# A change to a kernel

A Trainium2 kernel in raw Bass. Each change is traced through the code before it is run; then its result is given, and at the end why.

## The inputs

From the reference program:

~~~python
kernel_name = 'mk_conv_preact_d4_conv_nchw64_2818c5'
~~~

The reference program's inputs, by name, type and shape:

~~~text
x: float32 [8, 64, 96, 96]
L0_conv_W_qkv: float32 [384, 64]
L0_conv_W_out: float32 [64, 128]
L0_conv_b_out: float32 [64]
L0_conv_gamma: float32 [64]
L0_conv_beta: float32 [64]
L1_conv_W_off: float32 [128, 64, 3, 3]
L1_conv_W_conv: float32 [64, 64, 3, 3]
L1_conv_b_conv: float32 [64]
L2_conv_weight: float32 [64, 64, 3, 3]
L2_conv_bias: float32 [64]
L3_conv_weight: float32 [64, 64, 3, 3]
L3_conv_bias: float32 [64]
L3_conv_cm_weight: float32 [27, 72, 3, 3]
L3_conv_cm_bias: float32 [27]
~~~

## The kernel

This version passes the check below. Parts that the changes do not touch are left out, as marked.

~~~python
from contextlib import ExitStack
import concourse.bass as bass
from concourse import mybir
ALU = mybir.AluOpType
ACT = mybir.ActivationFunctionType
AX = mybir.AxisListType
F32 = mybir.dt.float32
I32 = mybir.dt.int32
C = 64
HW = 96
TOK = HW * HW
PAD1 = HW + 2
PAD2 = HW + 4
CHUNK = 1024
NCHUNK = TOK // CHUNK
TILES = TOK // 128
ROWS = 4
RT = HW // ROWS
PAIRS = RT // 2
RN = ROWS * HW
KK = 9
R = 2
DROWS = 8
DN = DROWS * HW
STEP_W = HW + 2 * R - 1
GROUPS = TILES // 2
STEPS = 4
# ... lines 28 to 34 stand in the diff
DIRECTIONS = ((0, 1), (1, -1), (1, 0), (1, 1))
PLANE = 20 * 512
CUT = 80
PIECES = PAD2 * PAD2 // CUT
PARTS = 4
CREDIT = 8
EPS = 1e-5
G_NORM = NCHUNK
G_TAPS = (G_NORM + 1, G_NORM + 1 + 6)
G_CONV = (G_TAPS[1] + 6, G_TAPS[1] + 10)
# ... lines 45 to 56 left out
class Chain:
    def __init__(self, engine, sem):
        self.engine, self.sem, self.count, self.before = engine, sem, 0, None
    def after(self):
        if self.before is not None:
            self.engine.wait_ge(*self.before)
            self.before = None
        return self.engine
    def own(self, instruction):
        instruction.then_inc(self.sem, 1)
        self.count += 1
        self.before = (self.sem, self.count)
        return self.before
    def named(self, instruction, sem, value):
        instruction.then_inc(sem, 1)
        self.before = (sem, value)
        return self.before
# ... lines 74 to 76 left out
    def restart(self):
        if self.before is not None:
            self.after()
            self.engine.sem_inc(self.sem, 1)
        if self.count:
            self.engine.sem_clear(self.sem)
        self.count = 0
def build(nc, x, Wqkv, Wout, b_out, gamma, beta, Woff, Wconv, b_conv, W2, b2, W3, b3, Wcm, bcm, out):
# ... lines 85 to 88 left out
    with ExitStack() as ctx:
        def sb(name, shape, dt=F32):
            return ctx.enter_context(nc.sbuf_tensor(name, shape, dt))
        def dram(name, shape):
            return nc.dram_tensor(name, shape, F32, kind="Internal").ap()
        def sem(name):
            s = ctx.enter_context(nc.semaphore(name))
            sems.append(s)
            return s
# ... lines 98 to 101 left out
        meta_dram = dram("indices_and_weights", (NP * 128, GROUPS * META))
# ... lines 103 to 105 left out
        R2 = sb("region2", [128, PAD1 * PAD1])
        T = sb("work", [128, 12 * DN + (DROWS + 2 * R) * STEP_W])
        ident = sb("ident", [128, 128])
# ... lines 109 to 114 left out
        wv = sb("wv", [128, C])
        wout = sb("wout", [128, C])
        woff = sb("woff", [128, 2, KK, 128])
        wconv = sb("wconv", [128, KK, 128])
        w2 = sb("w2", [96, 128])
# ... lines 120 to 132 left out
        at_bd = sb("at_bd", [128, 128])
        m_bd = sb("m_bd", [128, 2, 128])
        t1_sb = sb("t1_sb", [128, 2, C])
        sumq = sb("sumq", [128, 4])
        nmq = sb("nmq", [128, 2])
        kst = sb("kst", [128, 2, 64])
        zero = sb("zero", [128, 512])
        taps = sb("taps", [128, 2 * R + 2])
        first_row = sb("first_row", [128, 1])
        carry = sb("carry", [HW, 2, C])
        tabst = sb("tabst", [HW, 2, 2, 5, C])
# ... lines 144 to 150 stand in the diff
        ob = sb("ob", [128, GN])
        ps = ctx.enter_context(nc.psum_tensor("ps", [128, 8, 512], F32))
        setup_dma, setup_pool, setup_v, setup_pe, setup_a = map(sem, ("setup_dma", "setup_pool", "setup_v", "setup_pe", "setup_a"))
        dve_own, act_own = sem("dve_own"), sem("act_own")
        x_loaded = sem("x_loaded")
        gn_in, gn_avg, gn_var, gn_sd, gn_ready = map(sem, ("gn_in", "gn_avg", "gn_var", "gn_sd", "gn_ready"))
        staged, k_mm, k_sub, k_exp, k_norm, q_mm, q_max, q_exp, q_tr, q_cp = map(sem, (
            "staged", "k_mm", "k_sub", "k_exp", "k_norm", "q_mm", "q_max", "q_exp", "q_tr", "q_cp"))
        m_mm, m_cp, t1_mm, t1_cp, at_mm, at_cp, y_mm, y_cp = map(sem, (
            "m_mm", "m_cp", "t1_mm", "t1_cp", "at_mm", "at_cp", "y_mm", "y_cp"))
        y_scaled, x1_ready, x1_stored, xn1_ready = map(sem, ("y_scaled", "x1_ready", "x1_stored", "xn1_ready"))
        off_mm, off_read, clipped, parts_x, hats_y, hat_used, u_max, max_tr, deformed = map(sem, (
            "off_mm", "off_read", "clipped", "parts_x", "hats_y", "hat_used", "u_max", "max_tr", "deformed"))
        x1_back, conv_mm, conv_added = map(sem, ("x1_back", "conv_mm", "conv_added"))
        xn2_ready, c2_sum, c2_copied, c2_mm, c2_added = map(sem, ("xn2_ready", "c2_sum", "c2_copied", "c2_mm", "c2_added"))
        x3_stored, xn3_ready = sem("x3_stored"), sem("xn3_ready")
        n_copied, n_squared, n_tr, tab_cp, borders, cst_zeroed = map(sem, (
            "n_copied", "n_squared", "n_tr", "tab_cp", "borders", "cst_zeroed"))
        dots_loaded, norm_floor, norm_root, cos_made, cos_stored = map(sem, (
            "dots_loaded", "norm_floor", "norm_root", "cos_made", "cos_stored"))
        tab_put = (sem("tab_put0"), sem("tab_put1"))
        cos_put = (sem("cos_put0"), sem("cos_put1"))
        prods, cos_mm, cos_cp = map(sem, ("prods", "cos_mm", "cos_cp"))
        cs_loaded = (sem("cs_loaded0"), sem("cs_loaded1"))
        om_mm, om_cp, om_tr, om_tcp = map(sem, ("om_mm", "om_cp", "om_tr", "om_tcp"))
        sig_in, mask_made, meta_made, meta_put = map(sem, ("sig_in", "mask_made", "meta_made", "meta_put"))
# ... lines 177 to 183 stand in the diff
        pad2_1 = R1[:, :].rearrange("p (h w) -> p h w", w=PAD2)
        pad1_2 = R2[:, :].rearrange("p (h w) -> p h w", w=PAD1)
        xs = [T[:, i * CHUNK:(i + 1) * CHUNK] for i in range(2)]
        ek = [T[:, (2 + 2 * i) * CHUNK:(4 + 2 * i) * CHUNK] for i in range(2)]
        eq = T[:, 6 * CHUNK:8 * CHUNK]
        eqT = T[:, 8 * CHUNK:10 * CHUNK]
        u_, v_ = T[:, 0:DN], T[:, DN:2 * DN]
        cx = T[:, 2 * DN:6 * DN].rearrange("p (b n) -> p b n", b=4)
        hy = T[:, 6 * DN:8 * DN].rearrange("p (b n) -> p b n", b=2)
# ... lines 193 to 205 left out
        meta_all = R1[:, 7 * M:7 * M + GROUPS * META]
# ... lines 207 to 209 left out
        def setup():
# ... lines 211 to 221 left out
            s_offt = R2[:, 0:1152].rearrange("p (k i c) -> p k i c", k=KK, i=2)
            s_convt = R2[0:C, 1152:2304].rearrange("p (k i c) -> p k i c", k=KK, i=2)
            iy = R2[:, 3000:3000 + TILES]
            fy = R2[:, 3100:3100 + TILES]
            gy = R2[:, 3200:3200 + TILES]
            ty = R2[:, 3300:3300 + TILES]
            xx = R2[:, 3400:3400 + TILES]
            kyk = R2[:, 3500:3500 + KK]
            kxk = R2[:, 3510:3510 + KK]
# ... lines 231 to 252 left out
            with nc.Block() as block:
# ... lines 254 to 368 left out
                def _(pe):
                    pe.wait_ge(setup_pool, POOL_OPS)
                    pe.wait_ge(setup_v, 2)
                    for q, (src, cols, copies) in enumerate(steps):
# ... lines 373 to 375 left out
                        pe.matmul(ps[0:m, q % 8, 0:cols], src, ident[0:cols, 0:cols], start=True, stop=True).then_inc(setup_pe, 1)
                    pe.wait_ge(setup_v, 2 + len(steps))
                    for i in range(2):
                        mm = pe.matmul(ps[0:96, 0, 64 * i:64 * i + 64], w2rep[:, i].rearrange("p r m -> p (r m)"), ident[0:C, 0:C],
                                       start=True, stop=True)
                    mm.then_inc(setup_pe, 1)
# ... lines 382 to 398 left out
        def program(block, p, prepare, sample):
            before = p - 1
            tiles_groups = (1, 1) if sample else (0, 0)
            scale, shift = small[:, 0:1], small[:, 1:2]
# ... lines 403 to 406 left out
            c_out, c_gamma, c_beta, c_conv, c_b2, c_b3 = (chan[:, j:j + 1] for j in range(6))
# ... lines 408 to 421 left out
            def _(sp):
                def load_meta(g, slot):
                    sp.dma_start(metas[:, slot, :], meta_before[:, bass.ds(g * META, META)]).then_inc(meta_loaded[slot], 16)
                def load_res(g):
                    sp.dma_start(res[:, :], x3_before[:, bass.ds(g * GN, GN)]).then_inc(res_loaded, 16)
                def store_out(g):
                    sp.wait_ge(group_added, g + 2)
                    sp.dma_start(out_before[:, bass.ds(g * GN, GN)], ob[:, :]).then_inc(out_stored, 16)
                def group(g, e, last=False):
                    load_res(g)
                    if not last:
                        sp.wait_ge(weighted, g * STEPS + CREDIT)
# ... lines 434 to 453 left out
                def put_tile(t, e):
                    sp.wait_ge(cos_cp, t + 3)
                    for i in range(3):
                        planes = dotd[4 * i:4 * i + 4] if i < 2 else dotd[8:10]
                        of = cs[e][i:128:32] if i < 2 else cs[e][2:4]
                        sp.dma_start(planes[:, bass.ds(t * ROWS + 2, ROWS), 2:2 + HW], rows(of)).then_inc(cos_put[e], 16)
# ... lines 460 to 465 left out
                for t in range(RT):
                    put_tile(t, t % 2)
                    g = G_COSINES + t // 12
                    if sample and t % 12 == 2:
# ... lines 470 to 472 left out
                        sp.wait_ge(weighted, g * STEPS + CREDIT)
# ... lines 474 to 504 left out
                for h in range(PARTS):
                    g = G_OFFSETS + h
                    for u in range(PAIRS // PARTS):
                        q = h * (PAIRS // PARTS) + u
                        load_cosines(q, q % 2)
                        if sample and u == 0:
# ... lines 511 to 513 left out
                            if g + 1 < GROUPS:
                                sp.wait_ge(weighted, g * STEPS + CREDIT)
# ... lines 516 to 528 left out
            def _(pool):
                if not sample:
                    return
                with pool.Fori(0, GROUPS // 2) as j:
                    for e in range(2):
                        idx = metas[:, e, 0:STEPS * KK].bitcast(I32)
                        pool.wait_ge(meta_loaded[e], j * 16 + 16)
                        for s in range(STEPS):
                            pool.wait_ge(weighted, j * (2 * STEPS) + (e * STEPS + s + 1 - NG + CREDIT))
                            pool.sem_inc(gather_may_start, 1)
                            for k in range(KK):
                                pool.indirect_dma_start(
                                    out=G[:, s % NG, k, :], out_offset=None, in_=table,
                                    in_offset=bass.IndirectOffsetOnAxis(ap=idx[:, s * KK + k:s * KK + k + 1], axis=0),
                                ).then_inc(gathered[s % NG], 16)
            @block.vector
            def _(v):
                ch = Chain(v, dve_own)
                def group_norm(q, tiles, eps, affine=False):
                    ch.own(ch.after().bn_aggr(mv, bst[:, 0:tiles, :].rearrange("p t s -> p (t s)")))
                    ch.own(ch.after().tensor_tensor(tmp1, mv[:, 0:1], mv[:, 0:1], ALU.mult))
# ... lines 550 to 553 left out
                    ch.own(ch.after().tensor_tensor(tmp1, gm[:, 0:1], gm[:, 0:1], ALU.mult))
# ... lines 555 to 557 left out
                    ch.own(ch.after().reciprocal(scale, sd))
                    if affine:
                        ch.own(ch.after().tensor_tensor(scale, scale, c_gamma, ALU.mult))
                    ch.own(ch.after().scalar_tensor_tensor(out=shift, in0=gm[:, 0:1], scalar=-1.0, in1=scale, op0=ALU.mult, op1=ALU.mult))
# ... lines 562 to 565 left out
                def normalize_lower(out, in_, ready):
                    ch.own(ch.after().tensor_scalar(out[:, HW // 2:, :], in_[:, HW // 2:, :], scale, shift, ALU.mult, ALU.add))
# ... lines 568 to 573 left out
                    ch.own(ch.after().memset(view[:, border:side - border, side - border:side], 0.0))
                def weigh(g, slot, s, sum_on_pe):
                    b = s % NG
                    v.wait_ge(gathered[b], g * (KK * 16 * STEPS // NG) + KK * 16 * (s // NG + 1))
                    Gs = G[:, b].rearrange("p k (q c) -> p (k q) c", c=C)
                    Gq = G[:, b].rearrange("p k (q c) -> p q k c", c=C)
                    w = metas[:, slot, STEPS * KK + s * 4 * KK:STEPS * KK + (s + 1) * 4 * KK] if isinstance(slot, int) else \
                        metas[:].rearrange("p e m -> p (e m)")[:, bass.ds(slot * META + (STEPS * KK + s * 4 * KK), 4 * KK)]
                    if sum_on_pe:
                        v.wait_ge(transposed, g * STEPS + (s + 2))
# ... lines 584 to 596 stand in the diff
                        ins = ch.after().tensor_tensor(V[:, s % 2].rearrange("p (k c) -> p k c", c=C), G2[:, :, 0:C], G2[:, :, C:2 * C], ALU.add)
                    ch.named(ins, weighted, g * STEPS + (s + 1 + CREDIT))
                def finish(g):
                    v.wait_ge(proj_done, g * 2 + 4)
                    v.wait_ge(res_loaded, g * 16 + 16)
                    v.wait_ge(out_stored, g * 16 + 16)
                    ch.named(ch.after().scalar_tensor_tensor(out=ob[:, :], in0=ps[:, 7, 0:GN], scalar=c_b3, in1=res[:, :], op0=ALU.add, op1=ALU.add),
                              group_added, g + 2)
                def steps_of(g, slot, steps, sum_on_pe=True):
                    if sample:
                        for s in steps:
                            if s is None:
                                finish(g)
                            else:
                                weigh(g, slot, s, sum_on_pe)
                for s_, count in ((y_cp, 1), (off_read, 1), (hat_used, 2), (conv_added, 2), (c2_copied, 4), (c2_added, 4),
# ... lines 613 to 617 left out
                if not prepare:
                    with v.Fori(0, GROUPS) as g:
                        steps_of(g, g % 2, (0, 1, 2, 3, None), False)
                        ch.restart()
# ... lines 622 to 626 left out
                ek4 = [a.rearrange("p (i t d) -> p i t d", i=2, d=32) for a in ek]
                kmax, ksum = (kst[:, q, :].rearrange("p (i t) -> p i t", i=2) for q in range(2))
                wide = lambda a: a.unsqueeze(2).to_broadcast([128, 32, 32])
                def stage(c):
                    if c >= 2:
                        v.wait_ge(y_mm, 2 * (c - 1))
                    ch.named(ch.after().tensor_scalar(xs[c % 2], R1[:, c * CHUNK:(c + 1) * CHUNK], scale, shift, ALU.mult, ALU.add),
                              staged, c + 1)
                def keys(c, i):
                    v.wait_ge(k_mm, c * 2 + (i + 1))
                    kps = ps[:, 2 * i:2 * i + 2, :].rearrange("p b n -> p (b n)").rearrange("p (t d) -> p t d", d=32)
                    ch.own(ch.after().tensor_reduce(kmax[:, i], kps, AX.X, ALU.max))
                    ch.named(ch.after().tensor_tensor(ek4[c % 2][:, i], kps, wide(kmax[:, i]), ALU.subtract), k_sub, c * 2 + (i + 1))
                def normalize_keys(c, i):
                    v.wait_ge(k_exp, c * 2 + (i + 1))
                    ch.own(ch.after().tensor_reduce(ksum[:, i], ek4[c % 2][:, i], AX.X, ALU.add))
                    ch.own(ch.after().reciprocal(kmax[:, i], ksum[:, i]))
                    ch.named(ch.after().tensor_tensor(ek4[c % 2][:, i], ek4[c % 2][:, i], wide(kmax[:, i]), ALU.mult), k_norm, c * 2 + (i + 1))
                def statistics(c):
# ... lines 646 to 680 stand in the diff
                        ins = ch.after().tensor_copy(at_bd[q, q], ps[q, 7, 384:448])
                        if i == 0:
# ... lines 683 to 694 stand in the diff
                group_norm(1, 18, EPS, affine=True)
                for c in range(NCHUNK):
                    v.wait_ge(y_scaled, c + 1)
                    w = slice(c * CHUNK, c * CHUNK + CHUNK)
                    ch.named(ch.after().tensor_tensor(R2[:, w], R2[:, w], R1[:, w], ALU.add), x1_ready, c + 1)
                    for i in range(2):
                        ch.own(ch.after().bn_stats(bst[:, 2 * c + i, :], R2[:, 512 * (2 * c + i):512 * (2 * c + i) + 512]))
                group_norm(2, 18, EPS)
                normalize_lower(pad2_1[:, 2:2 + HW, 2:2 + HW], rows(x_flat2), xn1_ready)
# ... lines 704 to 712 left out
                ch.restart()
                nx_b = neg_y[:, :].unsqueeze(1).to_broadcast([128, DROWS, HW])
                for e in range(2):
                    with v.Fori(0, 6) as j:
# ... lines 717 to 722 left out
                        ny_b = neg_y[:, bass.ds(y0, DROWS)].unsqueeze(2).to_broadcast([128, DROWS, HW])
# ... lines 724 to 727 left out
                        ny4 = neg_y[:, bass.ds(y0, DROWS)].rearrange("p (b r) -> p b r", r=2).unsqueeze(3).to_broadcast([128, 4, 2, HW])
                        nx4 = neg_y[:, :].unsqueeze(1).unsqueeze(1).to_broadcast([128, 4, 2, HW])
# ... lines 730 to 734 left out
                        around = pad2_1[:, bass.ds(y0, DROWS + 2 * R), :]
                        ch.own(v.tensor_tensor(steps_x, around[:, :, 1:], around[:, :, :PAD2 - 1], ALU.subtract))
                        ch.named(ch.after().tensor_reduce(mx, T[:, 0:2 * DN], AX.X, ALU.max, apply_absolute_value=True), u_max, t + 1)
                        place(0)
                        v.wait_ge(max_tr, t + 1)
                        ch.own(ch.after().tensor_reduce(mxrow, ps[0:1, 4, 0:128], AX.X, ALU.max))
                        dst = pad1_2[:, bass.ds(y0 + 1, DROWS), 1:1 + HW]
                        def product(ia, q, to, earlier):
                            if ia == 0:
                                v.wait_ge(parts_x, t * 4 + PART_ORDER.index(q) + 1)
                            return ch.own(ch.at(earlier).tensor_tensor(rows(to), rows(cx[:, q]), steps_x[:, ia:ia + DROWS, q:q + HW], ALU.mult))
# ... lines 746 to 804 left out
                for j in range(4):
                    for e in range(3):
# ... lines 807 to 809 left out
                        for i in range(2):
                            im = slice(64 * i, 64 * i + 64)
                            for h in range(2):
# ... lines 813 to 815 left out
                                ins = ch.after().scalar_tensor_tensor(out=xt, in0=ps[of, 2 * (q % 2) + i, 0:RN], scalar=c_conv[im], in1=xt,
# ... lines 817 to 846 left out
                with v.Fori(0, 2) as j:
                    for e in range(12):
                        t = j * 12 + e
                        v.wait_ge(cos_mm, t + 1)
                        for k, (sy, sx) in enumerate(DIRECTIONS):
                            here = pad1_2[:, bass.ds(t * ROWS + 1, ROWS), 1:1 + HW]
                            there = pad1_2[:, bass.ds(t * ROWS + (1 + sy), ROWS), 1 + sx:1 + sx + HW]
                            ins = v.tensor_tensor(rows(pr[e % 2][:, k]), here, there, ALU.mult)
                        ins.then_inc(prods, 1)
# ... lines 856 to 878 left out
                for h in range(PARTS):
# ... lines 880 to 883 left out
                    half = lambda a: a.rearrange("p (g a) i k -> p g (a i k)", a=2)
                    ch.named(ch.after().tensor_copy(mk, sig[:, :, :, 18:27]), sig_in, h + 1)
                    for z, base, c0 in ((py, by, 0), (px, bx, 1)):
                        for i in range(2):
                            ch.own(ch.after().tensor_tensor(z[:, :, i, :], sig[:, :, i, c0:18:2], base[:, bass.ds(h * PT, PT), :], ALU.add))
                        ch.own(ch.after().tensor_scalar(z, z, -1.0, float(HW), ALU.max, ALU.min))
                    for which, z in enumerate((py, px)):
# ... lines 891 to 895 left out
                        if which == 0:
                            ch.own(ch.after().tensor_scalar(idx, fl, float(TAB_W), first_row[:, :], ALU.mult, ALU.add))
# ... lines 898 to 900 left out
                    ch.own(ch.after().tensor_copy(meta[:, :, 0:STEPS * KK].bitcast(I32), half(idx)))
                    v.wait_ge(mask_made, h + 1)
                    wts = meta[:, :, STEPS * KK:].rearrange("p g (m c) -> p g m c", c=4)
                    ch.own(ch.after().tensor_tensor(q1, px, mk, ALU.mult))
                    ch.own(ch.after().tensor_tensor(q2, mk, q1, ALU.subtract))
                    ch.own(ch.after().tensor_tensor(fl, q1, py, ALU.mult))
                    ch.own(ch.after().tensor_copy(wts[:, :, :, 3], half(fl)))
                    ch.own(ch.after().tensor_tensor(wts[:, :, :, 2], half(q1), half(fl), ALU.subtract))
                    ch.own(ch.after().tensor_tensor(fl, q2, py, ALU.mult))
                    ch.own(ch.after().tensor_copy(wts[:, :, :, 1], half(fl)))
                    ch.named(ch.after().tensor_tensor(wts[:, :, :, 0], half(q2), half(fl), ALU.subtract), meta_made, h + 1)
                    steps_of(h + G_OFFSETS, (h + G_OFFSETS) % 2, (None,))
                    ch.restart()
                ch.own(ch.after().tensor_scalar(first_row[:, :], first_row[:, :], -1.0, float(2 * (TAB_W + 1) + 2 * TAB), ALU.mult, ALU.add))
                ch.after()
            @block.scalar
            def _(act):
                ch = Chain(act, act_own)
                def affine(out, in_):
                    return nc.scalar.activation(out, in_, ACT.Identity, bias=shift, scale=scale)
# ... lines 921 to 925 left out
                def turned(g, s):
                    t2, i = s // 2, s % 2
                    if t2 == 0:
                        act.wait_ge(proj_done, g * 2 + (i + 1))
                    act.wait_ge(transposed, g * STEPS + (s + 3))
                    nc.scalar.copy(VT[:, i, 0:4, 128 * t2:128 * t2 + 128], ps[:, 5, :].rearrange("p (k n) -> p k n", k=4))
                    nc.scalar.copy(VT[0:64, i, 4, 128 * t2:128 * t2 + 128], ps[0:64, 6, 0:128]).then_inc(vt_copied, 1)
                def steps_of(g, steps):
                    if sample:
                        for s in steps:
# ... lines 936 to 962 stand in the diff
                root(0)
                half = lambda a, i: a[:, CHUNK * i:CHUNK * i + CHUNK]
                bank2 = lambda i: ps[:, 2 * i:2 * i + 2, :].rearrange("p b n -> p (b n)")
                def exp_keys(c):
# ... lines 967 to 989 stand in the diff
                    w = slice(c * CHUNK, c * CHUNK + CHUNK)
                    affine(R2[:, w], R2[:, w]).then_inc(y_scaled, 1)
                act.wait_ge(x1_ready, NCHUNK)
                act.dma_start(x1p, x_flat2).then_inc(x1_stored, 16)
                root(2)
                act.wait_ge(gn_ready, 3)
                normalize_upper(pad2_1[:, 2:2 + HW, 2:2 + HW], rows(x_flat2), xn1_ready)
                steps_of(G_NORM, range(STEPS))
                for e in range(2):
                    with act.Fori(0, 6) as j:
# ... lines 1000 to 1004 left out
                        for n, q in enumerate(PART_ORDER):
                            end, sign = (q - R + 1, -1.0) if q >= R else (R - q, 1.0)
                            ch.after()
                            ch.own(nc.scalar.activation(cx[:, q], v_, ACT.Relu, bias=taps[:, R - end:R - end + 1], scale=sign))
                            ch.after()
                            ch.named(nc.scalar.activation(cx[:, q], cx[:, q], ACT.Relu, bias=taps[:, 5:6], scale=-1.0), parts_x, t * 4 + (n + 1))
                        for ia in range(2 * R + 1):
# ... lines 1012 to 1015 left out
                            ch.own(nc.scalar.activation(hy[:, ia % 2], u_, ACT.Abs, bias=taps[:, ia:ia + 1]))
                            ch.after()
                            ch.named(nc.scalar.activation(hy[:, ia % 2], hy[:, ia % 2], ACT.Relu, bias=taps[:, 5:6], scale=-1.0), hats_y, t * 5 + (ia + 1))
                        for at in (3, 4, 5):
                            place(at)
                        ch.restart()
# ... lines 1022 to 1024 left out
                with act.Fori(0, 4) as j:
                    steps_of(j + G_CONV[0], range(STEPS))
# ... lines 1027 to 1029 left out
                with act.Fori(0, 2) as j:
                    for e in range(12):
                        t = j * 12 + e
                        act.wait_ge(c2_sum, t + 1)
                        for r in range(3):
                            p6 = slice(32 * r, 32 * r + 6)
                            ins = nc.scalar.copy(sums[p6, bass.ds(t * ROWS + r, ROWS), :], rows(ps[p6, e % 4, 0:RN]))
                        ins.then_inc(c2_copied, 1)
# ... lines 1038 to 1048 left out
                def feed(t, e):
# ... lines 1050 to 1052 left out
                    nc.scalar.copy(rows(nst[e]), here).then_inc(n_copied, 1)
                    nc.scalar.activation(rows(pr[e][:, 4]), here, ACT.Square).then_inc(n_squared, 1)
                def tabulate(t, e, puts):
                    act.wait_ge(cos_mm, t + 3)
                    act.wait_ge(cos_put[e], puts * 48 + 48)
                    nc.scalar.copy(cs[e], ps[:, e, 0:RN]).then_inc(cos_cp, 1)
# ... lines 1059 to 1062 left out
                    for i in range(2):
                        ins = nc.scalar.copy(tabst[:, e, i, 1:5, :], rows_in[:, i])
# ... lines 1065 to 1078 left out
                nc.scalar.copy(tabst[:, 0, :, 1, :], zero[0:HW, 0:2 * C].rearrange("p (i c) -> p i c", i=2)).then_inc(tab_cp, 1)
                act.wait_ge(norm_floor, 1)
                nc.scalar.activation(norm2, norm2, ACT.Sqrt).then_inc(norm_root, 1)
                def biased(q, e):
                    act.wait_ge(om_mm, q + 3)
                    act.wait_ge(om_tr, q + 1)
                    nc.scalar.activation(omt[e], ps[:, e, 0:RN], ACT.Identity, bias=bcm_sb[:, :]).then_inc(om_cp, 1)
# ... lines 1086 to 1105 left out
            def _(pe):
# ... lines 1107 to 1109 left out
                def project(i):
                    for k in range(5):
                        mm = pe.matmul(ps[64 * i:64 * i + 64, 7, 0:GN], w3[:, k, :], VT[:, i, k, :], start=k == 0, stop=k == 4,
                                       tile_position=(0, 64 * i))
                    mm.then_inc(proj_done, 1)
                def turn(g, s, sum_on_pe):
                    pe.wait_ge(weighted, g * STEPS + (s + 1 + CREDIT))
                    pe.wait_ge(vt_copied, g * STEPS + (s + 1))
                    for m in range(5):
                        out_m = ps[:, 5, 128 * m:128 * m + 128] if m < 4 else ps[0:64, 6, 0:128]
                        if sum_on_pe:
                            for q in range(4):
                                mm = pe.matmul(out_m, W[:, q, 128 * m:min(128 * m + 128, KK * C)], ident[:, :],
                                               start=q == 0, stop=q == 3)
                        else:
                            mm = pe.transpose(out_m, V[:, s % 2, 128 * m:min(128 * m + 128, KK * C)], ident[:, :])
                    mm.then_inc(transposed, 1)
                    if s == STEPS - 1:
                        pe.wait_ge(group_added, g + 1)
                        for i in range(2):
                            pe.wait_ge(vt_copied, g * STEPS + (s + 1 + i))
                            project(i)
                def steps_of(g, steps, sum_on_pe=True):
                    if sample:
                        for s in steps:
                            if s is not None:
                                turn(g, s, sum_on_pe)
                if not prepare:
                    with pe.Fori(0, GROUPS) as g:
                        steps_of(g, range(STEPS), False)
                    return
                group_mean(0, pair_avg[:, :])
                def key_matmuls(c):
                    pe.wait_ge(staged, c + 1)
                    for i in range(2):
                        if c > 0:
                            pe.wait_ge(q_cp, (c - 1) * 2 + (i + 1))
                        for t in range(8):
                            q = i * 8 + t
                            mm = pe.matmul(ps[:, q // 4, 128 * (q % 4):128 * (q % 4) + 128], xs[c % 2][:, 128 * t:128 * t + 128],
                                           wk[:, i, :], start=True, stop=True)
                        mm.then_inc(k_mm, 1)
                def query_matmuls(c):
                    for i in range(2):
                        pe.wait_ge(k_sub, c * 2 + (i + 1))
# ... lines 1155 to 1169 stand in the diff
                        for t in range(8):
# ... lines 1171 to 1179 stand in the diff
                    mm.then_inc(t1_mm, 1)
                    pe.wait_ge(t1_cp, c + 1)
                    for i in range(2):
# ... lines 1183 to 1196 stand in the diff
                pe.wait_ge(xn1_ready, 2)
                def offset_bank(e, j, b):
                    for k in range(KK):
                        mm = pe.matmul(ps[:, b, 0:RN], woff[:, e, k, :], conv_rhs(pad2_1, 2, j * 16 + 4 * b, k // 3 - 1, k % 3 - 1),
                                       start=k == 0, stop=k == KK - 1)
                    if b == 3:
                        mm.then_inc(off_mm, 1)
                def offset_tile(e, j, following):
                    t = j + 6 * e
                    pe.wait_ge(u_max, t + 1)
                    pe.matmul(ps[0:1, 4, 0:128], mx, ident[:, :], start=True, stop=True).then_inc(max_tr, 1)
# ... lines 1208 to 1223 left out
                def conv_quadrants(q):
                    b = 2 * (q % 2)
                    pe.wait_ge(conv_added, q + 1)
                    for k in range(KK):
                        for i in range(2):
                            im = slice(64 * i, 64 * i + 64)
                            for h in range(2):
                                to = slice(64 * h, 64 * h + 64)
                                rhs = conv_rhs(pad1_2, 1, (2 * q + (h + i) % 2) * ROWS, k // 3 - 1, k % 3 - 1)
                                mm = pe.matmul(ps[to, b + i, 0:RN], wconv[im, k, im], rhs[im],
                                               start=k == 0, stop=k == KK - 1, tile_position=(64 * i, 64 * h))
                    mm.then_inc(conv_mm, 1)
# ... lines 1236 to 1240 left out
                with pe.Fori(0, 2) as j:
                    for e in range(12):
                        t = j * 12 + e
                        pe.wait_ge(c2_copied, t + 1)
                        for q in range(3):
                            mm = pe.matmul(ps[0:96, e % 4, 0:RN], sum_to[:, q, :], conv_rhs(pad1_2, 1, t * ROWS, 0, 1 - q),
                                           start=q == 0, stop=q == 2)
                        mm.then_inc(c2_sum, 1)
# ... lines 1249 to 1258 left out
                with pe.Fori(0, 2) as j:
                    for tile in range(12):
# ... lines 1261 to 1265 left out
                        for k in range(5):
                            q = k % 4
                            mm = pe.matmul(ps[32 * q:32 * q + 4, e, 0:RN], sel[:, k // 4, :], pr[e][:, k, :], start=k < 4, stop=k > 0,
                                           tile_position=(0, 32 * q))
                        mm.then_inc(cos_mm, 1)
                        for r in range(ROWS):
                            mm = pe.transpose(ps[0:HW, 2 + e, 128 * r:128 * r + 128], nst[e][:, HW * r:HW * r + HW], ident[:, :])
                        mm.then_inc(n_tr, 1)
                        steps_of(j + G_COSINES, COSINE_PLACES[tile], False)
                pe.wait_ge(cos_cp, RT + 2)
                def offsets_and_mask(q, e):
# ... lines 1277 to 1285 left out
                    for dy in range(3):
                        for h in range(2):
                            mm = pe.matmul(ps[64 * h:64 * h + 64, e, 0:RN], wcs[:, dy, :],
                                           cst[e][:, dy + h * ROWS:dy + (h + 1) * ROWS, 0:HW], start=False, stop=dy == 2,
                                           tile_position=(0, 64 * h))
                    mm.then_inc(om_mm, 1)
                def turn_offsets(q, e):
                    pe.wait_ge(om_cp, q + 3)
                    pe.wait_ge(om_tcp, q + 1)
                    for a in range(3):
                        mm = pe.matmul(ps[:, 2 + e, 128 * a:128 * a + 128], omt[e][:, 128 * a:128 * a + 128], ident[:, :],
                                       start=True, stop=True)
                    mm.then_inc(om_tr, 1)
# ... lines 1299 to 1306 left out
        def stage(p, prepare, sample):
            with nc.Block() as block:
                program(block, p, prepare, sample)
            with nc.Block() as block:
                @block.sync
                def _(sp):
                    for s in sems:
                        if s not in gathered:
                            sp.sem_clear(s)
                @block.gpsimd
                def _(pool):
                    if sample:
                        for s in gathered:
                            pool.wait_ge(s, KK * 16 * STEPS // NG * GROUPS)
                        pool.dma_reset(range(gathered[0].num, gathered[-1].num + 1))
                        for s in gathered:
                            pool.sem_clear(s)
        stage(0, prepare=True, sample=False)
# ... lines 1325 to 1327 left out
        stage(NP, prepare=False, sample=True)
# ... lines 1329 to 1346 left out
~~~

## The check

Each version is built for the chip and then run in the instruction-level simulator with its race detector on. The run must end, and the outputs must be finite and agree with the reference within bounds. A version can fail by a data race, a semaphore race, a deadlock, NaN or inf, wrong values, a read of memory that it has not written, or a refusal by the build. The simulator fills memory that was never written with NaN and refuses most reads of bytes that still belong to an earlier tile.

## Change 1, to the kernel above

~~~diff
--- before.py
+++ after.py
@@ -28,7 +28,6 @@
 GN = 256
 NG = 2
 META = 4 * (KK + 4 * KK)
-WTS = STEPS * 4 * KK
 TAB_W = HW + 3
 TAB_H = HW + 2
 TAB = TAB_H * TAB_W
@@ -144,7 +143,6 @@
         metas = sb("metas", [128, 2, META])
         G = sb("gathered_corners", [128, NG, KK, 4 * C])
         V = sb("sampled", [128, 2, KK * C])
-        wact = sb("weights_of_group", [128, WTS])
         W = sb("weighted_corners", [128, 4, KK * C])
         VT = sb("sampled_by_channel", [128, 2, 5, GN])
         res = sb("res", [128, GN])
@@ -177,7 +175,6 @@
         meta_loaded = (sem("meta_loaded0"), sem("meta_loaded1"))
         gathered = [sem(f"gathered{i}") for i in range(NG)]
         gather_may_start = sem("gather_may_start")
-        lower_weighed = sem("lower_weighed")
         weighted, transposed, vt_copied, proj_done, group_added, res_loaded, out_stored = map(sem, (
             "weighted", "transposed", "vt_copied", "proj_done", "group_added", "res_loaded", "out_stored"))
         x_flat1, x_flat2 = R1[:, 0:TOK], R2[:, 0:TOK]
@@ -584,13 +581,7 @@
                         w4 = w.rearrange("p (k q) -> p q k", q=4).unsqueeze(3).to_broadcast([128, 4, KK, C])
                         ins = ch.after().tensor_tensor(W[:].rearrange("p q (k c) -> p q k c", c=C), Gq, w4, ALU.mult)
                     else:
-                        if prepare:
-                            ch.own(ch.after().tensor_tensor(Gs, Gs, w.unsqueeze(2).to_broadcast([128, 4 * KK, C]), ALU.mult))
-                        else:
-                            upper = G[:, b].rearrange("p k (q c) -> p k q c", c=C)[:, :, 0:2, :]
-                            w2 = w.rearrange("p (k q) -> p k q", q=4)[:, :, 0:2].unsqueeze(3).to_broadcast([128, KK, 2, C])
-                            ch.own(ch.after().tensor_tensor(upper, upper, w2, ALU.mult))
-                            v.wait_ge(lower_weighed, g * STEPS + (s + 1))
+                        ch.own(ch.after().tensor_tensor(Gs, Gs, w.unsqueeze(2).to_broadcast([128, 4 * KK, C]), ALU.mult))
                         G2 = G[:, b]
                         ch.own(ch.after().tensor_tensor(G2[:, :, 0:2 * C], G2[:, :, 0:2 * C], G2[:, :, 2 * C:4 * C], ALU.add))
                         v.wait_ge(transposed, g * STEPS + (s + 1))
@@ -646,35 +637,20 @@
                     v.wait_ge(y_cp, 2 * c + 3)
                     for i in range(2):
                         ch.own(ch.after().bn_stats(bst[:, 2 * c + i, :], R2[:, c * CHUNK + 512 * i:c * CHUNK + 512 * i + 512]))
-                def chunk(c):
-                    slot, more = c % 2, c + 1 < NCHUNK
-                    for i in range(2):
-                        v.wait_ge(q_mm, c * 2 + (i + 1))
-                        ch.named(ch.after().tensor_reduce(nmq[:, i:i + 1], ps[:, 2 * i:2 * i + 2, :].rearrange("p b n -> p (b n)"),
-                                                          AX.X, ALU.max, negate=True), q_max, c * 2 + (i + 1))
-                    if more:
-                        stage(c + 1)
-                    steps_of(c, slot, (0,), False)
-                    if c > 0:
-                        statistics(c - 1)
-                        steps_of(c - 1, 1 - slot, (None,))
-                    for i in range(2):
-                        normalize_keys(c, i)
-                    steps_of(c, slot, (1,), False)
-                    v.wait_ge(q_exp, c * 2 + 2)
-                    ch.own(ch.after().reciprocal(sumq[:, 2:4], sumq[:, 0:2]))
+                def query_maximum(c, i):
+                    v.wait_ge(q_mm, c * 2 + (i + 1))
+                    ch.named(ch.after().tensor_reduce(nmq[:, i:i + 1], ps[:, 2 * i:2 * i + 2, :].rearrange("p b n -> p (b n)"),
+                                                      AX.X, ALU.max, negate=True), q_max, c * 2 + (i + 1))
+                def keep_heads(c):
                     v.wait_ge(m_mm, c * 2 + 2)
                     for i in range(2):
                         ch.named(ch.after().scalar_tensor_tensor(out=m_bd[:, i, :], in0=ps[:, 7, 256 + 128 * i:384 + 128 * i],
                                                                  scalar=sumq[:, 2 + i:3 + i], in1=head_mask[:, :], op0=ALU.mult, op1=ALU.mult),
                                   m_cp, c * 2 + (i + 1))
-                    if more:
-                        keys(c + 1, 0)
+                def copy_t1(c):
                     v.wait_ge(t1_mm, c + 1)
                     ch.named(ch.after().tensor_copy(t1_sb[:].rearrange("p i c -> p (i c)"), ps[:, 7, 256:384]), t1_cp, c + 1)
-                    steps_of(c, slot, (2,), False)
-                    if more:
-                        keys(c + 1, 1)
+                def copy_at(c):
                     v.wait_ge(at_mm, c + 1)
                     for i in range(2):
                         q = slice(64 * i, 64 * i + 64)
@@ -683,12 +659,36 @@
                             ch.own(ins)
                         else:
                             ch.named(ins, at_cp, c + 1)
-                    steps_of(c, slot, (3,), False)
                 stage(0)
                 for i in range(2):
                     keys(0, i)
                 for c in range(NCHUNK):
-                    chunk(c)
+                    slot, more = c % 2, c + 1 < NCHUNK
+                    query_maximum(c, 0)
+                    if c > 0:
+                        copy_t1(c - 1)
+                    query_maximum(c, 1)
+                    if c > 0:
+                        copy_at(c - 1)
+                    steps_of(c, slot, (0,), False)
+                    normalize_keys(c, 0)
+                    if more:
+                        stage(c + 1)
+                    normalize_keys(c, 1)
+                    v.wait_ge(q_exp, c * 2 + 2)
+                    ch.own(ch.after().reciprocal(sumq[:, 2:4], sumq[:, 0:2]))
+                    if c > 0:
+                        statistics(c - 1)
+                        steps_of(c - 1, 1 - slot, (None,))
+                    steps_of(c, slot, (1,), False)
+                    if more:
+                        for i in range(2):
+                            keys(c + 1, i)
+                    steps_of(c, slot, (2,), False)
+                    keep_heads(c)
+                    steps_of(c, slot, (3,), False)
+                copy_t1(NCHUNK - 1)
+                copy_at(NCHUNK - 1)
                 statistics(NCHUNK - 1)
                 steps_of(NCHUNK - 1, (NCHUNK - 1) % 2, (None,))
                 ch.restart()
@@ -936,27 +936,8 @@
                             if s is not None:
                                 turned(g, s)
                 if not prepare:
-                    def weigh_lower(g, s):
-                        b = s % NG
-                        act.wait_ge(gathered[b], g * (KK * 16 * STEPS // NG) + KK * 16 * (s // NG + 1))
-                        if s == 0:
-                            weights = metas[:].rearrange("p e m -> p (e m)")[:, bass.ds(g % 2 * META + STEPS * KK, WTS)]
-                            ch.after()
-                            ch.own(nc.scalar.copy(wact[:, :], weights))
-                            ch.after()
-                        for k in range(KK):
-                            for q in range(2, 4):
-                                corner = G[:, b, k, C * q:C * q + C]
-                                n = (s * KK + k) * 4 + q
-                                ins = nc.scalar.activation(corner, corner, ACT.Identity, bias=zero[:, 0:1], scale=wact[:, n:n + 1])
-                        ins.then_inc(lower_weighed, 1)
                     with act.Fori(0, GROUPS) as g:
-                        for s in range(STEPS):
-                            weigh_lower(g, s)
-                            if s > 0:
-                                turned(g, s - 1)
-                        turned(g, STEPS - 1)
-                        ch.restart()
+                        steps_of(g, range(STEPS))
                     return
                 for i in range(3):
                     act.dma_start(R1[:, 3072 * i:3072 * i + 3072], xp[:, 3072 * i:3072 * i + 3072]).then_inc(x_loaded, 16)
@@ -967,23 +948,34 @@
                     for i in range(2):
                         act.wait_ge(k_sub, c * 2 + (i + 1))
                         nc.scalar.activation(half(ek[c % 2], i), half(ek[c % 2], i), ACT.Exp).then_inc(k_exp, 1)
+                def exp_queries(c, i):
+                    act.wait_ge(q_max, c * 2 + (i + 1))
+                    nc.scalar.activation(half(eq, i), bank2(i), ACT.Exp, bias=nmq[:, i:i + 1],
+                                         accum_out=sumq[:, i:i + 1]).then_inc(q_exp, 1)
+                def copy_queries(c, i):
+                    act.wait_ge(q_tr, c * 2 + (i + 1))
+                    nc.scalar.copy(half(eqT, i), bank2(i)).then_inc(q_cp, 1)
+                def copy_y(c, h):
+                    act.wait_ge(y_mm, 2 * c + (h + 1))
+                    nc.scalar.activation(R2[:, c * CHUNK + 512 * h:c * CHUNK + 512 * h + 512], ps[:, 4, :],
+                                         ACT.Identity, bias=c_out).then_inc(y_cp, 1)
                 exp_keys(0)
                 for c in range(NCHUNK):
                     for i in range(2):
-                        act.wait_ge(q_max, c * 2 + (i + 1))
-                        nc.scalar.activation(half(eq, i), bank2(i), ACT.Exp, bias=nmq[:, i:i + 1],
-                                             accum_out=sumq[:, i:i + 1]).then_inc(q_exp, 1)
-                    for i in range(2):
-                        act.wait_ge(q_tr, c * 2 + (i + 1))
-                        nc.scalar.copy(half(eqT, i), bank2(i)).then_inc(q_cp, 1)
-                    steps_of(c, (0, 1, 2))
-                    for h in range(2):
-                        act.wait_ge(y_mm, 2 * c + (h + 1))
-                        nc.scalar.activation(R2[:, c * CHUNK + 512 * h:c * CHUNK + 512 * h + 512], ps[:, 4, :],
-                                             ACT.Identity, bias=c_out).then_inc(y_cp, 1)
+                        exp_queries(c, i)
+                    for i in range(2):
+                        if c > 0:
+                            copy_y(c - 1, i)
+                        copy_queries(c, i)
+                    if c > 0:
+                        steps_of(c - 1, (3,))
+                    steps_of(c, (0,))
                     if c + 1 < NCHUNK:
                         exp_keys(c + 1)
-                    steps_of(c, (3,))
+                    steps_of(c, (1, 2))
+                for h in range(2):
+                    copy_y(NCHUNK - 1, h)
+                steps_of(NCHUNK - 1, (3,))
                 root(1)
                 act.wait_ge(gn_ready, 2)
                 for c in range(NCHUNK):
@@ -1155,15 +1147,12 @@
                         for h in range(2):
                             mm = pe.matmul(ps[:, 2 * i + h, :], wq[:, i, :], xs[c % 2][:, 512 * h:512 * h + 512], start=True, stop=True)
                         mm.then_inc(q_mm, 1)
-                key_matmuls(0)
-                query_matmuls(0)
-                for c in range(NCHUNK):
-                    for i in range(2):
-                        pe.wait_ge(q_exp, c * 2 + (i + 1))
-                        for q in range(8 * i, 8 * i + 8):
-                            mm = pe.transpose(ps[:, q // 4, 128 * (q % 4):128 * (q % 4) + 128], eq[:, 128 * q:128 * q + 128], ident[:, :])
-                        mm.then_inc(q_tr, 1)
-                    steps_of(c, (0,), False)
+                def transpose_queries(c, i):
+                    pe.wait_ge(q_exp, c * 2 + (i + 1))
+                    for q in range(8 * i, 8 * i + 8):
+                        mm = pe.transpose(ps[:, q // 4, 128 * (q % 4):128 * (q % 4) + 128], eq[:, 128 * q:128 * q + 128], ident[:, :])
+                    mm.then_inc(q_tr, 1)
+                def heads(c):
                     for i in range(2):
                         pe.wait_ge(q_cp, c * 2 + (i + 1))
                         pe.wait_ge(k_norm, c * 2 + (i + 1))
@@ -1171,9 +1160,7 @@
                             q = slice(128 * (8 * i + t), 128 * (8 * i + t) + 128)
                             mm = pe.matmul(ps[:, 7, 256 + 128 * i:384 + 128 * i], eqT[:, q], ek[c % 2][:, q], start=t == 0, stop=t == 7)
                         mm.then_inc(m_mm, 1)
-                    if c + 1 < NCHUNK:
-                        key_matmuls(c + 1)
-                    steps_of(c, (1,), False)
+                def small_products(c):
                     pe.wait_ge(m_cp, c * 2 + 2)
                     for i in range(2):
                         mm = pe.matmul(ps[:, 7, 256 + 64 * i:320 + 64 * i], m_bd[:, i, :], wout[:, :], start=True, stop=True)
@@ -1183,14 +1170,33 @@
                         mm = pe.matmul(ps[64 * i:64 * i + 64, 7, 384:448], wv[:, :], t1_sb[:, i, :], start=True, stop=True,
                                        tile_position=(0, 64 * i))
                     mm.then_inc(at_mm, 1)
-                    steps_of(c, (2,), False)
+                def y_half(c, h):
                     pe.wait_ge(at_cp, c + 1)
-                    for h in range(2):
-                        pe.wait_ge(y_cp, 2 * c + (h + 1))
-                        pe.matmul(ps[:, 4, :], at_bd[:, :], xs[c % 2][:, 512 * h:512 * h + 512], start=True, stop=True).then_inc(y_mm, 1)
+                    pe.wait_ge(y_cp, 2 * c + (h + 1))
+                    pe.matmul(ps[:, 4, :], at_bd[:, :], xs[c % 2][:, 512 * h:512 * h + 512], start=True, stop=True).then_inc(y_mm, 1)
+                key_matmuls(0)
+                query_matmuls(0)
+                for c in range(NCHUNK):
+                    if c > 0:
+                        small_products(c - 1)
+                    for i in range(2):
+                        transpose_queries(c, i)
+                        if c > 0:
+                            y_half(c - 1, i)
+                    if c > 0:
+                        steps_of(c - 1, (3,), False)
+                    steps_of(c, (0,), False)
+                    if c + 1 < NCHUNK:
+                        key_matmuls(c + 1)
+                    heads(c)
+                    steps_of(c, (1,), False)
                     if c + 1 < NCHUNK:
                         query_matmuls(c + 1)
-                    steps_of(c, (3,), False)
+                    steps_of(c, (2,), False)
+                small_products(NCHUNK - 1)
+                for h in range(2):
+                    y_half(NCHUNK - 1, h)
+                steps_of(NCHUNK - 1, (3,), False)
                 group_mean(1, oct_avg[:, :])
                 group_mean(2, pair_avg[:, :])
                 pe.wait_ge(borders, 1)
~~~

### Trace

1. The diff, in order.
 - `WTS`, `wact` and `lower_weighed` go, so SBUF shrinks.
 - `weigh`: without PE summing, DVE multiplies all four corners of `G[:, b]` by `w` in every stage.
 - DVE loop: `chunk` is split into `query_maximum`, `keep_heads`, `copy_t1` and `copy_at`. The last two run one trip later, `normalize_keys` moves ahead of `stage`/`statistics`/`finish`, and `keys(c + 1)` moves ahead of `keep_heads`.
 - ACT: `weigh_lower` goes and a plain `steps_of` stays. In the chunk loop `copy_y` and step 3 run one trip later.
 - PE: `small_products`, `y_half` and step 3 run one trip later. Banks 0-3 hold keys, queries and transposes; bank 4 holds y; banks 5 and 6 hold the turned samples. Bank 7 holds the projection in columns 0:256 and m, t1 and at in 256:512.

2. Does anything still need the removed weighing? `lower_weighed` had one increment on ACT and one wait on DVE, and both go. The wait on `gathered[b]` stays at the head of `weigh`. `Gs` has 36 blocks of 64, and `w` has 4*KK = 36 entries broadcast over C = 64; the `(k q)` orders agree. The dynamic slot still has its `metas` slice. ACT no longer writes `G`, so the add over `G2` depends on DVE's own `ch.after()` alone. ACT's `Fori` makes no chain entries, so it needs no restart.

3. Starting values follow from the waits: `y_cp` is set to 1 by the `(y_cp, 1)` list. The targets of `turn`, `turned` and `finish` imply `weighted` 8, `transposed` 2, `vt_copied` 1, `proj_done` 2 and `group_added` 1. The lines setting those are partly left out; each paired wait and increment agrees with them.

4. Can trip c = 0 stall? PE runs key and query matmuls, waits `q_exp` 1 and 2 for the transposes, then runs turn(0,0). DVE does both query maxima, weigh(0,0), key normalization, `stage(1)` with no y wait, then `keys(1)`. PE's `key_matmuls(1)` needs `staged` 2 and `q_cp` 1 and 2; ACT copies queries before turned(0,0). `heads(0)` needs `k_norm` 2, already issued. It flows.

5. Can a middle trip, c = 4, stall? PE starts with `small_products(3)`: `m_cp` 8 comes from `keep_heads(3)`, one trip back on DVE. `t1_cp` 4 comes from `copy_t1(3)`, between the two query maxima. `transpose_queries(4, 0)` waits `q_exp` 9. `y_half(3, 0)` waits `at_cp` 4 and `y_cp` 7, that is 1 + 6 from chunks 0 to 2. `y_half(3, 1)` waits `y_cp` 8, made by `copy_y(3, 0)`, which ACT issues before `copy_queries(4, 0)`.
 turn(3,3) needs turned(3,2), finished last trip on ACT, and then turned(3,3), which ACT runs right after the query copies. DVE's `stage(5)` waits `y_mm` 8, met by `y_half(3, 1)`; `statistics(3)` waits `y_cp` 9. `finish(3)` waits `proj_done` 10 = 2 + 8. No cycle appears.

6. The last trip, c = 8: `more` is false; afterwards DVE does `copy_t1(8)` and `copy_at(8)`, PE `small_products(8)` and both y halves, ACT both `copy_y`. turn(8,3) and turned(8,3) follow, then `finish(8)`. The counts close at `y_mm` 18 and `y_cp` 19.

7. Are the SBUF buffers safe under the shift? `xs[(c + 1) % 2]` is overwritten after `y_mm` 2c, hence after `y_half(c - 1, 1)`. `ek[(c + 1) % 2]` was last read by `heads(c - 1)`, whose `m_mm` DVE awaited in `keep_heads(c - 1)`. `eqT` is rewritten after `q_tr` of chunk c, whose transposes follow `heads(c - 1)`; the Trainium skill says matmuls complete in program order. `at_bd`, `t1_sb` and `m_bd` are rewritten after a later PE product that follows their last reader. `sumq[:, 0:2]` is read before DVE emits the next `q_max`. These hold.

8. Banks 0-3: key matmuls i wait `q_cp`, queries i wait `k_sub`, transposes i wait `q_exp`; each names the reader of its bank pair. Bank 4 alternates through `y_mm` and `y_cp`. Banks 5 and 6 use `vt_copied`.

9. Bank 7 needs its order rebuilt. PE writes it as t1(c-1), at(c-1), project(c-1) inside turn(c-1,3), then `heads(c)`. DVE reads it in `copy_t1(c - 1)`, `copy_at(c - 1)`, `finish(c - 1)`, `keep_heads(c)`. project(c-1) follows the `at_cp` wait in `y_half`, and it waits `pe.wait_ge(group_added, g + 1)`, which is `finish(c - 2)`. What holds `heads(c)` back until `finish(c - 1)` has read `ps[:, 7, 0:GN]`?

10. `heads(c)` waits `q_cp` and `pe.wait_ge(k_norm, c * 2 + (i + 1))`. Formerly `statistics(c - 1)` and the `None` step preceded `normalize_keys(c, i)` on DVE, so `k_norm` carried the order through DVE's chain. Now both `normalize_keys` calls precede `steps_of(c - 1, 1 - slot, (None,))`. The other PE waits between project(c-1) and `heads(c)` are weighted(c,0), `vt_copied` 4c+1, `staged` c+2 and `q_cp`; every DVE increment among them precedes `finish(c - 1)`, and the ACT ones do not depend on it.

11. With c = 1: project(0) raises `proj_done` to 4, which releases `finish(0)`. After project(0), PE goes on through turn(1,0), `key_matmuls(2)` and `heads(1)`. `k_norm` 4 is emitted before the reciprocal, the two `bn_stats` of `statistics(0)` and `finish(0)`. `heads(1)` thus writes bank 7 columns 256:512 on all partitions while `finish(0)` may read columns 0:256. `group_added` 2 is first awaited by PE in turn(1,3), after `heads(1)`.

12. Do disjoint columns save it? The bytes differ, but the Trainium skill's PSUM page says two engines on one bank and quadrant collide even at disjoint columns, and must be guarded by bank and quadrant. Both accesses span all four quadrants. The sampling stages repeat this for c = 1 to 8; stage 0 does not sample and escapes.

13. Weighing: no deadlock, stale buffer or wrong count was found. The fault is the lost order between `finish(c - 1)` and `heads(c)` in bank 7, a PE write against a DVE read. DVE has only a short tail between `k_norm` and `finish`, while `heads` issues sixteen matmuls, so overlap is likely. The forecast is a PSUM bank conflict in the first sampled stage. The remaining doubt is whether timing or a byte-level check lets the disjoint columns through.

Verdict before the run: it fails with a data race (chance of passing: 24 in 100).

### Result

The version failed with a data race.

~~~text
PsumBankConflict: PSUM bank conflict (core 0): DVE READ(ps) and the earlier PE WRITE(ps) both use PSUM bank 7, partitions 0-31, and nothing orders them: the earlier instruction is PE instruction #2235 and engine DVE is only synchronized with PE instructions through #2201.
Prior Instruction I-14474 :  PE Matmult out=[dt.float32@ps_set+3968:[[4096, 128], [1, 128]]] in=[dt.float32@work_set+5632:[[10404, 128], [1, 128]], dt.float32@work_set+9728:[[10404, 128], [1, 128]]] start_tensor_calc=False stop_tensor_calc=False tile_size=(128, 128) tile_position=(0, 0) 
Current Instruction I-9089 : DVE TensorScalarPtr wait:S[dve_own]>=53 out=[dt.float32@ob_set:[[256, 128], [1, 256]]] in=[dt.float32@ps_set+3584:[[4096, 128], [1, 256]], dt.float32@chan_set+5:[[6, 128], [1, 1]], dt.float32@res_set:[[256, 128], [1, 256]]] op0=AluOpType.add reverse0=False op1=AluOpType.add reverse1=False apply_transpose=False is_tensor_scalar_addr=False is_scalar_tensor_tensor=True is_tensor_tensor_scan=False negate_second_output=False  update:S[group_added]++1
~~~

## Trying a fix

Steps 9 to 11 found it. PE's output at 3968 is bank 7 column 384, `heads` with i = 1; operands 5632 and 9728 give `ek[1]` and t = 4, an odd chunk. DVE's read at 3584 is `finish(c - 1)`. PE needs a wait on `group_added`.

~~~diff
--- before.py
+++ after.py
@@ -1154,4 +1154,6 @@
                     mm.then_inc(q_tr, 1)
                 def heads(c):
+                    if sample and c > 0:
+                        pe.wait_ge(group_added, c + 1)
                     for i in range(2):
                         pe.wait_ge(q_cp, c * 2 + (i + 1))
~~~

`finish(c - 1)` raises `group_added` to c + 1, so `heads(c)` starts after its read. Its inputs, `proj_done` 2c + 2, `y_cp` 2c + 1 and `q_exp` 2c + 2, come from PE work ahead of `heads(c)`, so no cycle is seen. The guard spares the stage that never runs `finish`. Other bank 7 pairs are ordered by `m_cp`, `t1_cp` and `at_cp`. The left-out SP lines for `res` and the output, and a hidden second fault, are the remaining risk. Chance of passing: 88 in 100.

The patched version passed the check.

The run confirms that the added wait closes the reported fault and brings no deadlock; the patched version was not run on a chip. It cures the fault: `group_added` c + 1 is raised only after the DVE read in `finish(c - 1)`. It gives up the overlap of `heads(c)` with `statistics(c - 1)` and `finish(c - 1)`. Moving both ahead of `normalize_keys(c, 0)` would be another place, not run. The forecast's list for the other bank 7 pairs leaves out `proj_done` and `group_added`, which pair `project` with `finish`.

## Why change 1 failed

The deciding rule is in the message: a TensorE write and a VectorE read use one bank and quadrant and nothing orders them. The Trainium skill's PSUM page gives the harm: the two at the same time collide even at disjoint columns, raising an error and mostly giving wrong read data. Before the change, `finish(c - 1)` stood ahead of `normalize_keys` on DVE's chain, so `k_norm` carried the order to `heads(c)`. A chip is harmed whenever the two overlap (not run).

The trace in hindsight. The forecast was right. Step 10 decided it: it found that the reordering took away the order that `k_norm` had carried; step 12 supplied the bank rule. One detail in steps 1 and 4 is false: only `normalize_keys(c, 0)` moves ahead of `stage(c + 1)`, while `normalize_keys(c, 1)` still follows it; both precede `finish(c - 1)`, so the forecast does not change. Step 12 is too wide where it lets the sampling stages repeat the fault: `stage(NP, prepare=False, sample=True)` samples, but its PE program returns at `if not prepare:` before `heads`, so it escapes as stage 0 does. Recounted: `finish(3)` waits `proj_done` 10, `stage(5)` waits `y_mm` 8, `heads(1)` waits `k_norm` 4, and the totals `y_mm` 18 and `y_cp` 19 hold. Step 3 rested partly on left-out lines for the starting values, as it said. Step 13's doubt whether a byte-level check would let disjoint columns through is settled: the message names the bank and partitions. The message does not print the stage or the chunk number. The patched version passed with one added wait, so the check found no second fault behind the first.

To carry over. When a software pipeline is reordered, list for each two engines that use the same quadrant of one PSUM bank what orders the later access behind the earlier one, and check that a semaphore increment which carried that order still follows the earlier access, even where the columns are disjoint.
